# Message-passing graph layer: edge-frame tensor products, scatter-add, layer norm

A Trainium2 kernel in Tile, and a series of changes to it. Each change is traced through the code, then its result is given.

The kernel takes edges in groups of 2048. For each group it gathers source rows by indirect DMA, forms destination rows with one-hot matmuls, reflects the vector features into the edge frame (`rotate`), applies two weighted layers on TensorE, reflects the result back (`back`) and adds it into `acc` by an accumulating DMA. `windows` software-pipelines the groups: every job has an offset, group g's jobs stand at `S * g + off` with `S = 16`, and the sorted list is the order in which the code issues them. Tiles come from pools whose tags have a fixed number of slots, and the framework derives semaphores from the tiles each instruction reads and writes. A count of failed window tests picks `windows` or the plain loop `anywhere`. `layer_norm` then normalises `acc` into the output.

## The inputs

The reference program's inputs, by name, type and shape:

~~~text
x: float32 [12500, 32]
src: int32 [412500]
dst: int32 [412500]
edge_attr_10: float32 [412500, 10]
edge_attr_3: float32 [412500, 3]
edge_weight: float32 [412500]
L0_gnn_fc1_w1: float32 [10, 16]
L0_gnn_fc1_w2: float32 [16, 512]
L0_gnn_fc2_w1: float32 [10, 16]
L0_gnn_fc2_w2: float32 [16, 384]
~~~

## The kernel

This version passes the check below.

~~~python
from contextlib import ExitStack
from types import SimpleNamespace
import concourse.bass as bass
import concourse.tile as tile
from concourse import mybir
from concourse.masks import make_identity
from concourse._compat import with_exitstack
F32 = mybir.dt.float32
BF16 = mybir.dt.bfloat16
I32 = mybir.dt.int32
AF = mybir.ActivationFunctionType
OP = mybir.AluOpType
AX = mybir.AxisListType
PSUM = bass.MemoryType.PSUM
DRAM = bass.MemoryType.DRAM
P = 128
NJ = 4
NT = 4
BE = P * NT
GE = NJ * BE
C = NJ * NT
WIN = P // NJ
CH = 8
SQRT3 = 3.0**0.5
EPS = 1e-5
@with_exitstack
def gnn(ctx, tc, a, acc):
    nc = tc.nc
    N, D = a["x"].shape
    NG = a["src"].shape[1] // C
    H = 16
    nt, nv, ns, ng, sy = nc.tensor, nc.vector, nc.scalar, nc.gpsimd, nc.sync
    const = ctx.enter_context(tc.tile_pool(name="const", bufs=1))
    dram = ctx.enter_context(tc.tile_pool(name="dram", bufs=1, space=DRAM))
    ident = const.tile([P, P], F32, name="ident")
    make_identity(nc, ident)
    negI = const.tile([P, P], BF16, name="negI")
    nv.tensor_scalar_mul(negI, ident, -1.0)
    r1 = const.tile([P, 4, 4, 8], F32, name="r1")
    nv.memset(r1, 0.0)
    for k in range(4):
        nv.tensor_reduce(r1[:, k, k, :], ident.rearrange("p (h w) -> p w h", w=8), AX.X, OP.add)
    jk = const.tile([P, NJ, 4], F32, name="jk")
    nv.tensor_reduce(jk, ident.rearrange("p (j k u) -> p j k u", j=NJ, k=4), AX.X, OP.add)
    jm = const.tile([P, NJ], F32, name="jm")
    nv.tensor_reduce(jm, jk, AX.X, OP.add)
    r2 = const.tile([P, 2, 2, 2, NJ, 4], F32, name="r2")
    nv.memset(r2, 0.0)
    for w in range(2):
        nv.tensor_add(r2[:, 0, w, w, :, 0], jk[:, :, 0], jk[:, :, 1])
        nv.tensor_copy(r2[:, 0, w, w, :, 1], jk[:, :, 2])
        nv.tensor_copy(r2[:, 0, w, w, :, 2], jk[:, :, 3])
        nv.tensor_add(r2[:, 1, w, w, :, 0], jk[:, :, 0], jk[:, :, 1])
        nv.tensor_add(r2[:, 1, w, w, :, 1], jk[:, :, 2], jk[:, :, 3])
    perm = const.tile([P, NJ, 2, 2, 8], F32, name="perm")
    for q in range(2):
        nv.tensor_copy(perm[:, :, q], ident.rearrange("p (j q k u) -> p j q k u", j=NJ, q=2, k=2)[:, :, 0])
    iota_i = const.tile([P, P], I32, name="iota_i")
    ng.iota(iota_i, pattern=[[1, P]], base=0, channel_multiplier=0)
    iota = const.tile([P, P], F32, name="iota")
    nv.tensor_copy(iota, iota_i)
    lane_i = const.tile([P, 1], I32, name="lane_i")
    ng.iota(lane_i, pattern=[[0, 1]], base=0, channel_multiplier=1)
    lane = const.tile([P, 1], F32, name="lane")
    nv.tensor_copy(lane, lane_i)
    nlane = const.tile([P, 1], F32, name="nlane")
    nv.tensor_copy(nlane, lane)
    for j in range(1, NJ):
        nv.scalar_tensor_tensor(nlane, jm[:, j:j + 1], -float(WIN * j), nlane, op0=OP.mult, op1=OP.add)
    lower = const.tile([P, P], F32, name="lower")
    ng.memset(lower, 1.0)
    ng.affine_select(lower, lower, pattern=[[-1, P]], compare_op=OP.is_ge, fill=0.0, base=0, channel_multiplier=1)
    spare = const.tile([P, 1], F32, name="spare")
    nv.tensor_scalar(spare, lane, float(N), None, op0=OP.add)
    w1bd = const.tile([NJ * 10, 2, H, NJ], F32, name="w1bd")
    wt = const.tile([96, 4, P], BF16, name="wt")
    wl = const.tile([P, 8, 2, 4, 8], BF16, name="wl")
    idx_g = const.tile([P, NG], I32, name="idx_g")
    idx_s = const.tile([P, NG], I32, name="idx_s")
    nw0 = const.tile([P, NG], F32, name="nw0")
    nwoff = const.tile([P, NG], F32, name="nwoff")
    d0 = const.tile([P, NG, NJ], F32, name="d0")
    stray = const.tile([1, 1], I32, name="stray")
    sy.dma_start(acc[0:N, :], a["x"])
    with tc.tile_pool(name="pre", bufs=1) as pre:
        zero = pre.tile([P, D], F32, name="zero")
        nv.memset(zero, 0.0)
        sy.dma_start(acc[N:N + P, :], zero)
        nv.memset(w1bd, 0.0)
        w1t = pre.tile([NJ * 10, 2, H], F32, name="w1t")
        for j in range(NJ):
            for l, w in enumerate((a["fc1_w1"], a["fc2_w1"])):
                sy.dma_start(w1t[j * 10:(j + 1) * 10, l, :], w)
        nv.tensor_scalar_mul(w1t, w1t, 1.0 / 10.0**0.5)
        jten = pre.tile([NJ * 10, NJ], F32, name="jten")
        nv.tensor_reduce(jten, ident[:NJ * 10, :NJ * 10].rearrange("p (j e) -> p j e", e=10), AX.X, OP.add)
        for j in range(NJ):
            nv.tensor_mul(w1bd[:, :, :, j], w1t, jten[:, j:j + 1, None].to_broadcast([NJ * 10, 2, H]))
        def parts(dst, w, shape, tag):
            d = pre.tile(shape, F32, name=f"d{tag}")
            nv.tensor_copy(dst[:, 0], w)
            nv.tensor_sub(d, w, dst[:, 0])
            nv.tensor_copy(dst[:, 1], d)
            nv.tensor_sub(d, d, dst[:, 1])
            nv.tensor_copy(dst[:, 2], d)
        a1 = 1.0 / 32.0**0.5
        wa = pre.tile([16, 4, H, 8], F32, name="wa")
        for ty in range(4):
            sy.dma_start(wa[:, ty], a["fc1_w2"][:, ty * 128:(ty + 1) * 128].rearrange("h (u w) -> u h w", w=8))
        nv.tensor_scalar_mul(wa, wa, 0.25 * a1)
        nv.tensor_scalar_mul(wa[:, 2], wa[:, 2], SQRT3)
        wap = pre.tile([16, 3, 4, P], BF16, name="wap")
        parts(wap, wa.rearrange("u t h w -> u t (h w)"), [16, 4, P], "a")
        was = dram.tile([4, 16, 3, P], BF16, name="was")
        for ty in range(4):
            sy.dma_start(was[ty], wap[:, :, ty, :])
        for ty in range(4):
            b = 0
            for n in (3, 2, 1):
                sy.dma_start(wt[b:b + 16 * n, ty, :], was[ty, :, 0:n, :])
                b += 16 * n
        wb = pre.tile([H, 6, 8, 8], F32, name="wb")
        sy.dma_start(wb.rearrange("h t u w -> h (t u w)"), a["fc2_w2"])
        nv.tensor_scalar_mul(wb, wb, 0.25 * 0.25)
        nv.tensor_scalar_mul(wb[:, 4], wb[:, 4], SQRT3)
        wr = pre.tile([H, 8, 2, 4, 8], F32, name="wr")
        for q, kinds in enumerate(((0, 1, 5, 5), (2, 3, 4, 5))):
            for k, ty in enumerate(kinds):
                nv.tensor_copy(wr[:, :, q, k, :], wb[:, ty].rearrange("h u w -> h w u"))
        wbp = pre.tile([H, 3, 512], BF16, name="wbp")
        parts(wbp, wr.rearrange("h w q k u -> h (w q k u)"), [H, 512], "b")
        wbs = dram.tile([H, 3, 512], BF16, name="wbs")
        sy.dma_start(wbs, wbp)
        b = 0
        wlf = wl.rearrange("p w q k u -> p (w q k u)")
        for n in (3, 3, 2):
            sy.dma_start(wlf[b:b + 16 * n, :], wbs[:, 0:n, :])
            b += 16 * n
        w0 = pre.tile([P, NG], F32, name="w0")
        woff = pre.tile([P, NG], F32, name="woff")
        drow = pre.tile([P, NG, NT, NJ], I32, name="drow")
        sy.dma_start(drow.rearrange("p g t j -> p (g t j)"), a["dst"][0:1, :].to_broadcast([P, NG * C]))
        nv.tensor_copy(d0, drow[:, :, 0, :])
        nv.tensor_scalar_mul(w0, d0[:, :, 0], jm[:, 0:1])
        for j in range(1, NJ):
            nv.scalar_tensor_tensor(w0, d0[:, :, j], jm[:, j:j + 1], w0, op0=OP.mult, op1=OP.add)
        nv.tensor_scalar(w0, w0, nlane, None, op0=OP.add)
        nv.tensor_sub(woff, w0, d0[:, :, 0])
        nv.tensor_scalar_mul(nw0, w0, -1.0)
        nv.tensor_scalar_mul(nwoff, woff, -1.0)
        nv.tensor_scalar(idx_g, w0, float(N - 1), None, op0=OP.min)
        nv.tensor_scalar(idx_s, d0[:, :, 0], lane, None, op0=OP.add)
        dall = pre.tile([P, NG, NT, NJ], I32, name="dall")
        sy.dma_start(dall.rearrange("p g t j -> p (g t j)"), a["dst"])
        dlf = pre.tile([P, NG, NT, NJ], F32, name="dlf")
        nv.tensor_copy(dlf, dall)
        nv.tensor_sub(dlf, dlf, d0[:, :, None, :].to_broadcast([P, NG, NT, NJ]))
        lim = pre.tile([P, 4], F32, name="lim")
        nv.tensor_reduce(lim[:, 0:1], dlf.rearrange("p g t j -> p (g t j)"), AX.X, OP.max)
        nv.tensor_reduce(lim[:, 1:2], woff, AX.X, OP.max)
        nv.tensor_reduce(lim[:, 2:3], dlf.rearrange("p g t j -> p (g t j)"), AX.X, OP.min)
        nv.tensor_reduce(lim[:, 3:4], woff, AX.X, OP.min)
        nv.tensor_scalar(lim[:, 0:1], lim[:, 0:1], WIN - 0.5, None, op0=OP.is_gt)
        nv.tensor_scalar(lim[:, 1:2], lim[:, 1:2], P - 0.5, None, op0=OP.is_gt)
        nv.tensor_scalar(lim[:, 2:4], lim[:, 2:4], -0.5, None, op0=OP.is_lt)
        one = pre.tile([P, 1], F32, name="one")
        nv.memset(one, 1.0)
        with tc.tile_pool(name="pre_ps", bufs=1, space=PSUM) as pps:
            pl = pps.tile([1, 4], F32, name="pl")
            nt.matmul(pl, one, lim, start=True, stop=True)
            out_of = pre.tile([1, 1], F32, name="out_of")
            nv.tensor_reduce(out_of, pl, AX.X, OP.add)
            nv.tensor_copy(stray, out_of)
    def stages(w, ps, dr):
        def chunk(q, n, g0):
            c = n * C
            tb = w.tile([P, CH, 7 * C], F32, name="tb", bufs=2)
            si = w.tile([P, CH * C], I32, name="si", bufs=2)
            v = w.tile([P, 3, CH * C], F32, name="v", bufs=1)
            sq = w.tile([P, 3, CH * C], F32, name="sq", bufs=1)
            n2 = w.tile([P, CH * C], F32, name="n2", bufs=1)
            y = w.tile([P, CH * C], F32, name="y", bufs=1)
            z = w.tile([P, CH * C], F32, name="z", bufs=1)
            q["tb"], q["si"] = tb, si
            n2, y, z = n2[:, :c], y[:, :c], z[:, :c]
            r = tb[:, :n, 0:48].rearrange("p g (k c) -> p k g c", k=3)
            rz = tb[:, :n, 32:48]
            sg = tb[:, :n, 80:96]
            def by_group(x):
                return x.rearrange("p (g c) -> p g c", c=C)
            sy.dma_start(v[:, :, :c], a["vec"][:, :, bass.ds(g0 * C, c)])
            sy.dma_start(tb[:, :n, 96:112], by_group(a["weight"][:, bass.ds(g0 * C, c)]))
            sy.dma_start(si[:, :c], a["src"][:, bass.ds(g0 * C, c)])
            yield
            ns.activation(sq[:, :, :c], v[:, :, :c], AF.Square)
            yield
            ng.tensor_add(n2, sq[:, 0, :c], sq[:, 1, :c])
            yield
            ng.tensor_add(n2, n2, sq[:, 2, :c])
            yield
            ns.activation(z, n2, AF.Sqrt)
            yield
            nv.reciprocal(y, z)
            yield
            ng.tensor_mul(z, n2, y)
            yield
            ng.tensor_mul(z, z, y)
            yield
            nv.tensor_scalar(z, z, -0.5, 1.5, op0=OP.mult, op1=OP.add)
            yield
            ng.tensor_mul(y, y, z)
            yield
            ng.tensor_mul(r, v[:, :, :c].rearrange("p k (g c) -> p k g c", c=C),
                          by_group(y)[:, None].to_broadcast([P, 3, n, C]))
            yield
            nv.tensor_scalar(sg, rz, 0.0, 2.0, op0=OP.is_ge, op1=OP.mult)
            nv.tensor_scalar(sg, sg, -1.0, None, op0=OP.add)
            yield
            ng.tensor_mul(by_group(z), sg, rz)
            yield
            nv.tensor_scalar(z, z, 1.0, None, op0=OP.add)
            nv.reciprocal(y, z)
            yield
            ng.tensor_mul(tb[:, :n, 48:80].rearrange("p g (k c) -> p k g c", k=2), r[:, 0:2],
                          by_group(y)[:, None].to_broadcast([P, 2, n, C]))
        def views(t):
            tb = t["q"]["tb"][:, t["i"], :]
            t["r"] = tb[:, 0:48].rearrange("p (k c) -> p k c", k=3)
            t["p"] = tb[:, 48:80].rearrange("p (k c) -> p k c", k=2)
            t["s"] = tb[:, 80:96]
            t["n"] = tb[:, 96:112]
        def start(t):
            g = t["g"]
            t["xg"] = w.tile([P, C, 2, D], F32, name="xg", bufs=2)
            xw = t["xw"] = w.tile([P, D], F32, name="xw", bufs=3)
            ng.indirect_dma_start(out=xw, out_offset=None, in_=a["x"],
                                  in_offset=bass.IndirectOffsetOnAxis(ap=idx_g[:, g:g + 1], axis=0))
        def gather(t, c):
            i = t["i"] * C + c
            ng.indirect_dma_start(out=t["xg"][:, c, 0, :], out_offset=None, in_=a["x"],
                                  in_offset=bass.IndirectOffsetOnAxis(ap=t["q"]["si"][:, i:i + 1], axis=0))
        def load(t):
            g = t["g"]
            em = t["em"] = w.tile([NJ * 10, BE], F32, name="em", bufs=2)
            sy.dma_start(em, a["emb"][g])
            dt = t["dt"] = w.tile([P, BE], I32, name="dt", bufs=2)
            for j in range(NJ):
                sy.dma_start(dt[j * WIN:(j + 1) * WIN, :], a["dst_t"][g, j:j + 1, :].to_broadcast([WIN, BE]))
        def is_zero(x, y, bias):
            ns.activation(x, y, AF.Abs, bias=bias)
            ns.activation(x, x, AF.Relu, bias=1.0, scale=-1.0)
        def onehot(t):
            g = t["g"]
            oh = t["oh"] = w.tile([P, BE], F32, name="oh", bufs=1)
            is_zero(oh, t["dt"], nw0[:, g:g + 1])
            bd = t["bd"] = w.tile([P, NJ, D], F32, name="bd", bufs=1)
            ng.tensor_mul(bd, t["xw"][:, None, :].to_broadcast([P, NJ, D]), jm[:, :, None].to_broadcast([P, NJ, D]))
        def dest(t):
            px = ps.tile([P, NT, NJ * D], F32, name="px", tag="misc", bufs=2)
            for k in range(NT):
                nt.matmul(px[:, k, :], t["oh"][:, k * P:(k + 1) * P], t["bd"].rearrange("p j d -> p (j d)"), start=True, stop=True)
            ns.activation(t["xg"][:, :, 1, :], px.rearrange("p t (j d) -> p (t j) d", j=NJ), AF.Copy)
        def places(t):
            po = ps.tile([P, NT, P], F32, name="pt", tag="misc", bufs=2)
            for k in range(NT):
                nt.matmul(po[:, k, :], t["oh"][:, k * P:(k + 1) * P], ident, is_transpose=True, start=(k == 0), stop=True,
                          skip_group_check=True)
            oe = t["oe"] = w.tile([P, C, WIN], F32, name="oe", bufs=6)
            ns.activation(oe.rearrange("p c n -> p (c n)"), po.rearrange("p t q -> p (t q)"), AF.Copy)
        def rotate(t, n):
            xg = t["xg"]
            xt = xg.rearrange("p (t j) s d -> p t j s d", t=NT)
            if n == 0:
                t["fe"] = w.tile([P, NT, 4, 2, 8, NJ], F32, name="fe", bufs=2)
                t["m"] = w.tile([P, 3, C * 2, 8], F32, name="m", bufs=1)
            fe, m = t["fe"], t["m"]
            def kind(k):
                return fe[:, :, k].rearrange("p t s u j -> p t j s u")
            al = kind(1).rearrange("p t j s u -> p t j (s u)")
            dd = m[:, 0]
            ddt = dd.rearrange("p (t j s) u -> p t j (s u)", t=NT, s=2)
            ddc = dd.rearrange("p (c s) u -> p c (s u)", s=2)
            pd = m[:, 1:3].rearrange("p k (c s) u -> p k c (s u)", s=2)
            if n == 0:
                ns.activation(kind(0), xt[:, :, :, :, 0:8], AF.Copy)
                for s in range(2):
                    nv.tensor_mul(m.rearrange("p k (c s) u -> p k c s u", s=2)[:, :, :, s],
                                  xg[:, :, s, 8:32].rearrange("p c (k u) -> p k c u", k=3),
                                  t["r"][:, :, :, None].to_broadcast([P, 3, C, 8]))
            elif n == 1:
                nv.tensor_add(m[:, 0], m[:, 0], m[:, 1])
            elif n == 2:
                nv.tensor_add(al, ddt, m[:, 2].rearrange("p (t j s) u -> p t j (s u)", t=NT, s=2))
            elif n == 3:
                nv.tensor_mul(dd.rearrange("p (c s) u -> p c s u", s=2), xg[:, :, :, 24:32],
                              t["s"][:, :, None, None].to_broadcast([P, C, 2, 8]))
            elif n == 4:
                nv.tensor_add(ddt, ddt, al)
            elif n == 5:
                nv.tensor_mul(pd, ddc[:, None].to_broadcast([P, 2, C, 16]), t["p"][:, :, :, None].to_broadcast([P, 2, C, 16]))
            else:
                k = n - 6
                nv.tensor_sub(kind(2 + k), xt[:, :, :, :, 8 + 8 * k:16 + 8 * k],
                              m[:, 1 + k].rearrange("p (t j s) u -> p t j s u", t=NT, s=2))
        def split(pt, f3, lo, k, func=AF.Copy, scale=1.0):
            if k:
                nt.matmul(pt[lo:, :], negI[lo:, lo:], f3[lo:, k - 1, :], start=False, stop=True, skip_group_check=True)
            if func == AF.Copy:
                ns.activation(f3[lo:, k, :], pt[lo:, :], AF.Copy)
            else:
                ns.activation(f3[lo:, k, :], pt[lo:, :], func, scale=scale if k < 2 else 1.0)
        def feat(t, kp, k):
            fe = t["fe"]
            if k == 0:
                t["pf"] = pf = ps.tile([P, BE], F32, name="pf", tag="misc", bufs=2)
                for i in range(NT):
                    src = fe[:, i, 2 * kp:2 * kp + 2].rearrange("p k s u j -> p (k s u j)")
                    nt.matmul(pf[:, i * P:(i + 1) * P], src, ident, is_transpose=True, start=(i == 0), stop=True, skip_group_check=True)
                t["f3"] = w.tile([P, 3, BE], BF16, name="f3", bufs=2)
            split(t["pf"], t["f3"], 0, k)
            if k == 2:
                sc = t["sc", kp] = dr.tile([3, P, BE], BF16, name=f"sc{kp}")
                sy.dma_start(sc.rearrange("a l n -> l a n"), t["f3"])
        def stack(t, kd):
            sc = t["sc", kd // 2]
            k = kd % 2
            st = t["st", kd] = w.tile([96, NJ, BE], BF16, name=f"st{kd}", bufs=2)
            b = 0
            for part, rep in enumerate((3, 2, 1)):
                src = sc[part, k * 64:(k + 1) * 64, :].rearrange("(i j) n -> i (j n)", j=NJ)
                sy.dma_start(st[b:b + 16 * rep].rearrange("p j n -> p (j n)"), src[:, None, :].to_broadcast([16, rep, NJ * BE]))
                b += 16 * rep
        def hidden(t, k):
            if k == 0:
                ph = t["ph"] = ps.tile([P, BE], F32, name="ph", tag="misc", bufs=2)
                nt.matmul(ph, w1bd.rearrange("p l h j -> p (l h j)"), t["em"], start=True, stop=True)
                t["h3"] = w.tile([P, 3, BE], BF16, name="h3", bufs=1)
            split(t["ph"], t["h3"], 64, k, AF.Relu, 1.0 - 2.0**-8)
            if k == 0:
                h1 = w.tile([64, BE], F32, name="h1", bufs=1)
                ns.activation(h1, t["ph"][0:64, :], AF.Relu)
                s1 = t["s1"] = dr.tile([64, BE], F32, name="s1")
                sy.dma_start(s1, h1)
            if k == 2:
                s2 = t["s2"] = dr.tile([3, 64, BE], BF16, name="s2")
                sy.dma_start(s2.rearrange("a l n -> l a n"), t["h3"][64:128])
        def stack_h(t):
            hr = t["hr"] = w.tile([P, NJ, BE], F32, name="hr", bufs=2)
            sy.dma_start(hr.rearrange("p j n -> p (j n)"),
                         t["s1"].rearrange("(i j) n -> i (j n)", j=NJ)[:, None, :].to_broadcast([16, 8, NJ * BE]))
            h2 = t["h2"] = w.tile([P, NJ, BE], BF16, name="h2", bufs=3)
            b = 0
            for part, rep in enumerate((3, 3, 2)):
                src = t["s2"][part].rearrange("(i j) n -> i (j n)", j=NJ)
                sy.dma_start(h2[b:b + 16 * rep].rearrange("p j n -> p (j n)"), src[:, None, :].to_broadcast([16, rep, NJ * BE]))
                b += 16 * rep
        def first_fill(t, s):
            kp, j = divmod(s, NJ)
            pw = ps.tile([P, 2, BE], F32, name="pw", tag="pw", bufs=2)
            st = [t["st", k] for k in (2 * kp, 2 * kp + 1)]
            if kp == 0:
                for q in range(2):
                    nt.matmul(pw[:, q], wt[:, 2 * q], st[0][:, j], start=True, stop=False)
                    nt.matmul(pw[:, q], wt[:, 2 * q + 1], st[1][:, j], start=False, stop=True)
            else:
                for q in range(2):
                    nt.matmul(pw[:, q], wt[:, 3], st[q][:, j], start=True, stop=True)
            t["pw1", s] = pw
        def first_mul(t, s):
            pw = t.pop(("pw1", s))
            kp, j = divmod(s, NJ)
            pr = w.tile([P, 2, BE], F32, name="p1", bufs=5)
            nv.tensor_mul(pr, pw, t["hr"][:, None, j].to_broadcast([P, 2, BE]))
            t.setdefault("p1", {})[kp, j] = pr
        def first_sum(t, k):
            if k == 0:
                t["pb"] = ps.tile([P, BE], F32, name="pb", bufs=1)
            pb = t["pb"]
            for j in range(NJ):
                nt.matmul(pb[32 * j:32 * j + 32, :], r1[:, k].rearrange("p a b -> p (a b)"), t["p1"][k // 2, j][:, k % 2],
                          start=(k == 0), stop=(k == 3))
        def between(t, k):
            if k == 0:
                g12 = t["g12"] = w.tile([P, 2, BE], F32, name="g12", bufs=2)
                ns.activation(g12[:, 0], t["pb"], AF.Copy)
            else:
                g12 = t["g12"]
                pq = ps.tile([P, BE], F32, name="pq", tag="pb", bufs=1)
                nt.matmul(pq, perm.rearrange("p a b c d -> p (a b c d)"), g12[:, 0], start=True, stop=True)
                ns.activation(g12[:, 1], pq, AF.Copy)
        WS = ((0, 2), (4, 6), (1, 3), (5, 7))
        def second_fill(t, s):
            q, m = divmod(s, 4)
            pw = ps.tile([P, 2, BE], F32, name="pw", tag="pw", bufs=2)
            for i, wi in enumerate(WS[m]):
                for j in range(NJ):
                    nt.matmul(pw[32 * j:32 * j + 32, i], wl[:, wi, q].rearrange("p k u -> p (k u)"), t["h2"][:, j], start=True, stop=True)
            t["pw2", s] = pw
        def second_mul(t, s):
            pw = t.pop(("pw2", s))
            q, m = divmod(s, 4)
            pr = w.tile([P, 2, BE], F32, name="p2", bufs=4)
            nv.tensor_mul(pr, pw, t["g12"][:, None, q].to_broadcast([P, 2, BE]))
            t.setdefault("p2", {})[q, m] = pr
        def second_sum(t, q, v):
            if v == 0:
                t["po", q] = ps.tile([P, BE], F32, name="po", bufs=1)
            po = t["po", q]
            for m in (2 * v, 2 * v + 1):
                for i, wi in enumerate(WS[m]):
                    c = wi // 2
                    nt.matmul(po[32 * c:32 * c + 32, :], r2[:, q, v].rearrange("p a b c -> p (a b c)"), t["p2"][q, m][:, i],
                              start=(v == 0), stop=(v == 1))
            if v == 1:
                if q == 0:
                    t["o"] = w.tile([P, 2, BE], F32, name="o", bufs=2)
                ns.activation(t["o"][:, q], po, AF.Copy)
        def out_t(t, q):
            pe = ps.tile([P, NT, 8, NJ, 4], F32, name="pe", tag="misc", bufs=2)
            for k in range(NT):
                nt.matmul(pe[:, k].rearrange("p w j o -> p (w j o)"), t["o"][:, q, k * P:(k + 1) * P], ident, is_transpose=True,
                          start=(k == 0), stop=True, skip_group_check=True)
            if q == 0:
                t["ms"] = w.tile([P, 5, C, 8], F32, name="ms", bufs=2)
                t["ce"] = w.tile([P, 3, C, 8], F32, name="ce", bufs=1)
                t["th"] = w.tile([P, 2, C, 8], F32, name="th", bufs=1)
            def ev(dst, o, f):
                ns.activation(dst.rearrange("p (t j) w -> p t j w", t=NT), pe[:, :, :, :, o].rearrange("p t w j -> p t j w"), f)
            if q == 0:
                ev(t["th"][:, 1], 0, AF.Tanh)
                ev(t["ce"][:, 0], 1, AF.Copy)
                ev(t["ce"][:, 1], 2, AF.Copy)
            else:
                ev(t["th"][:, 0], 0, AF.Tanh)
                ev(t["ce"][:, 2], 1, AF.Copy)
        def back(t, n):
            ce, ms = t["ce"], t["ms"]
            if n == 0:
                t["tw"] = w.tile([P, 3, C, 8], F32, name="tw", bufs=1)
                t["td"] = w.tile([P, 2, C, 8], F32, name="td", bufs=1)
            tw, td = t["tw"], t["td"]
            r, sg = t["r"], t["s"]
            if n == 0:
                nv.tensor_mul(tw[:, 0:2], ce[:, 0:2], t["p"][:, :, :, None].to_broadcast([P, 2, C, 8]))
            elif n == 1:
                nv.tensor_add(td[:, 0], tw[:, 0], tw[:, 1])
            elif n == 2:
                nv.tensor_sub(td[:, 1], td[:, 0], ce[:, 2])
            elif n == 3:
                nv.tensor_mul(tw, td[:, 1, None].to_broadcast([P, 3, C, 8]), r[:, :, :, None].to_broadcast([P, 3, C, 8]))
            elif n == 4:
                nv.tensor_sub(ms[:, 2:4], ce[:, 0:2], tw[:, 0:2])
            elif n == 5:
                nv.tensor_mul(td[:, 0], td[:, 0], sg[:, :, None].to_broadcast([P, C, 8]))
            elif n == 6:
                nv.scalar_tensor_tensor(ms[:, 4], td[:, 0], -1.0, tw[:, 2], op0=OP.mult, op1=OP.subtract)
            elif n == 7:
                nv.tensor_mul(ms[:, 0:2], t["th"], t["n"][:, None, :, None].to_broadcast([P, 2, C, 8]))
            else:
                nv.tensor_mul(ms[:, 2:5], ms[:, 2:5], ms[:, 0, None].to_broadcast([P, 3, C, 8]))
        def shift(t):
            sh = t["sh"] = w.tile([P, P], F32, name="sh", bufs=1)
            is_zero(sh, iota, nwoff[:, t["g"]:t["g"] + 1])
        def add(t, k):
            g = t["g"]
            if k == 0:
                pm = t["pm"] = ps.tile([P, 2, D], F32, name="pm", tag="misc", bufs=2)
                for i in range(NT):
                    for j in range(NJ):
                        nt.matmul(pm[32 * j:32 * j + 32, 0, :], t["oe"][:, i * NJ + j, :], t["ms"][:, 1:5, i * NJ + j, :],
                                  start=(i == 0), stop=(i == NT - 1))
                sm = t["sm"] = w.tile([P, D], F32, name="sm", bufs=2)
                ns.activation(sm, pm[:, 0, :], AF.Copy)
            elif k == 1:
                pm = t["pm"]
                nt.matmul(pm[:, 1, :], t["sh"], t["sm"], start=True, stop=True)
                tot = t["tot"] = w.tile([P, D], F32, name="tot", bufs=2)
                ns.activation(tot, pm[:, 1, :], AF.Copy)
            else:
                ng.indirect_dma_start(out=acc, out_offset=bass.IndirectOffsetOnAxis(ap=idx_s[:, g:g + 1], axis=0),
                                      in_=t["tot"], in_offset=None, compute_op=OP.add)
        def load_any(i):
            q = {}
            for _ in chunk(q, 1, i):
                pass
            t = {"g": i, "i": 0, "q": q}
            views(t)
            di = w.tile([P, C], I32, name="di")
            sy.dma_start(di, a["dst"][:, bass.ds(i * C, C)])
            em = t["em"] = w.tile([NJ * 10, BE], F32, name="em", bufs=2)
            sy.dma_start(em, a["emb"][bass.ds(i, 1)].rearrange("o e n -> (o e) n"))
            xg = t["xg"] = w.tile([P, C, 2, D], F32, name="xg", bufs=2)
            for c in range(C):
                for s, idx in enumerate((q["si"], di)):
                    ng.indirect_dma_start(out=xg[:, c, s, :], out_offset=None, in_=a["x"],
                                          in_offset=bass.IndirectOffsetOnAxis(ap=idx[:, c:c + 1], axis=0))
            t["df"] = w.tile([P, C], F32, name="df")
            nv.tensor_copy(t["df"], di)
            return t
        def add_any(t):
            df = t["df"]
            for c in range(C):
                pr = ps.tile([P, P], F32, name="pr", tag="misc")
                nt.transpose(pr, df[:, c:c + 1].to_broadcast([P, P]), ident)
                sel = w.tile([P, P], F32, name="sel")
                cnt = w.tile([P, 1], F32, name="cnt")
                nv.scalar_tensor_tensor(sel, pr, df[:, c:c + 1], lower, op0=OP.is_equal, op1=OP.mult, accum_out=cnt)
                pm = ps.tile([P, D], F32, name="pa", tag="misc")
                nt.matmul(pm, sel, t["ms"][:, 1:5, c, :], start=True, stop=True)
                tot = w.tile([P, D], F32, name="tota")
                ns.activation(tot, pm, AF.Copy)
                off = w.tile([P, 1], F32, name="off")
                nv.tensor_sub(off, spare, df[:, c:c + 1])
                nv.scalar_tensor_tensor(off, cnt, 1.5, off, op0=OP.is_gt, op1=OP.mult)
                row = w.tile([P, 1], I32, name="row")
                nv.tensor_add(row, off, df[:, c:c + 1])
                ng.indirect_dma_start(out=acc, out_offset=bass.IndirectOffsetOnAxis(ap=row, axis=0),
                                      in_=tot, in_offset=None, compute_op=OP.add)
        return SimpleNamespace(**{k: v for k, v in locals().items() if callable(v)})
    def windows(f):
        jobs = []
        def at(g, off, fn, *args):
            jobs.append((S * g + off, len(jobs), fn, args))
        S = 16
        for g in range(NG):
            if g % CH == 0:
                q = {}
                n = min(CH, NG - g)
                steps = f.chunk(q, n, g)
                for i in range(15):
                    at(g, -66 if i == 0 else -62 + 1.25 * i, next, steps, None)
            t = {"g": g, "i": g % CH, "q": q}
            at(g, -34, f.views, t)
            at(g, -46, f.start, t)
            for c in range(C):
                at(g, -45.9 + c, f.gather, t, c)
            at(g, -34, f.load, t)
            at(g, -28.5, f.onehot, t)
            at(g, -27.5, f.dest, t)
            for n in range(8):
                at(g, -25.5 + n, f.rotate, t, n)
            for k in range(3):
                at(g, -15.5 + k, f.feat, t, 0, k)
                at(g, -14.4 + k, f.hidden, t, k)
                at(g, -11.5 + k, f.feat, t, 1, k)
            for k in range(2):
                at(g, -12 + k, f.stack, t, k)
                at(g, -8 + k, f.stack, t, 2 + k)
            at(g, -10, f.stack_h, t)
            for s in range(8):
                at(g, 2 * s, f.first_mul, t, s)
                at(g, 2 * s - 1.1, f.first_fill, t, s)
                at(g, 19 + 2 * s, f.second_mul, t, s)
                at(g, 19 + 2 * s - 1.1, f.second_fill, t, s)
            for k in range(4):
                at(g, (7.3, 8.3, 15.3, 16.3)[k], f.first_sum, t, k)
                at(g, (22.3, 26.3, 30.3, 34.3)[k], f.second_sum, t, k // 2, k % 2)
            at(g, 16.4, f.between, t, 0)
            at(g, 20.3, f.between, t, 1)
            at(g, 42.5, f.out_t, t, 0)
            at(g, 43.5, f.out_t, t, 1)
            for n in range(9):
                at(g, 44.6 + n, f.back, t, n)
            at(g, 50.7, f.shift, t)
            at(g, -26.4, f.places, t)
            at(g, 55.5, f.add, t, 0)
            at(g, 56.5, f.add, t, 1)
            at(g, 58, f.add, t, 2)
        for _, _, fn, args in sorted(jobs, key=lambda j: j[:2]):
            fn(*args)
    def anywhere(f):
        with tc.For_i(0, NG, 1) as i:
            t = f.load_any(i)
            for n in range(8):
                f.rotate(t, n)
            for k in range(3):
                f.feat(t, 0, k)
            for k in range(3):
                f.feat(t, 1, k)
            for k in range(3):
                f.hidden(t, k)
            for k in range(4):
                f.stack(t, k)
            f.stack_h(t)
            for s in range(8):
                f.first_fill(t, s)
                f.first_mul(t, s)
                if s % 4 == 3:
                    f.first_sum(t, s // 4 * 2)
                    f.first_sum(t, s // 4 * 2 + 1)
            f.between(t, 0)
            f.between(t, 1)
            for s in range(8):
                f.second_fill(t, s)
                f.second_mul(t, s)
                if s % 2:
                    f.second_sum(t, s // 4, s % 4 // 2)
            f.out_t(t, 0)
            f.out_t(t, 1)
            for n in range(9):
                f.back(t, n)
            f.add_any(t)
    def pools(body):
        with ExitStack() as e:
            body(stages(e.enter_context(tc.tile_pool(name="w", bufs=2)),
                        e.enter_context(tc.tile_pool(name="ps", bufs=2, space=PSUM)),
                        e.enter_context(tc.tile_pool(name="dr", bufs=3, space=DRAM))))
    n_stray = nc.values_load(stray, min_val=0, max_val=4 * P)
    with tc.If(n_stray == 0) as cmp:
        pools(windows)
    with cmp.Else():
        pools(anywhere)
def layer_norm(tc, acc, out):
    nc = tc.nc
    N, D = out.shape
    NP = max(p for p in range(1, P + 1) if N % p == 0)
    NB = N // NP
    with tc.tile_pool(name="fin", bufs=1) as fin:
        xs = fin.tile([NP, NB, D], F32, name="xs")
        xf = xs.rearrange("p n d -> p (n d)")
        nc.sync.dma_start(xf, acc[0:N, :].rearrange("(p n) d -> p (n d)", p=NP))
        m = fin.tile([NP, NB], F32, name="m")
        nc.vector.tensor_reduce(m, xs, AX.X, OP.add)
        nc.vector.tensor_scalar_mul(m, m, 1.0 / D)
        nc.vector.tensor_sub(xs, xs, m[:, :, None].to_broadcast([NP, NB, D]))
        sq = fin.tile([NP, NB, D], F32, name="sq")
        nc.vector.tensor_mul(sq, xs, xs)
        v = fin.tile([NP, NB], F32, name="v")
        nc.vector.tensor_reduce(v, sq, AX.X, OP.add)
        nc.vector.tensor_scalar(v, v, 1.0 / D, EPS, op0=OP.mult, op1=OP.add)
        s = fin.tile([NP, NB], F32, name="s")
        y = fin.tile([NP, NB], F32, name="y")
        nc.scalar.activation(s, v, AF.Sqrt)
        nc.vector.reciprocal(y, s)
        nc.vector.tensor_mul(s, v, y)
        nc.vector.tensor_mul(s, s, y)
        nc.vector.tensor_scalar(s, s, -0.5, 1.5, op0=OP.mult, op1=OP.add)
        nc.vector.tensor_mul(y, y, s)
        nc.vector.tensor_mul(xs, xs, y[:, :, None].to_broadcast([NP, NB, D]))
        nc.sync.dma_start(out.rearrange("(p n) d -> p (n d)", p=NP), xf)
def program(tc, a, out):
    N, D = out.shape
    with tc.manual_schedule():
        with tc.tile_pool(name="acc", bufs=1, space=DRAM) as pool:
            acc = pool.tile([N + P, D], F32, name="acc")
            gnn(tc, a, acc)
            layer_norm(tc, acc, out)
def layout(x, src, dst, edge_attr_10, edge_attr_3, edge_weight,
           L0_gnn_fc1_w1, L0_gnn_fc1_w2, L0_gnn_fc2_w1, L0_gnn_fc2_w2):
    import numpy as np
    n = len(src)
    ng = -(-n // GE)
    fill = ng * GE - n
    def groups(a, last=True):
        a = np.asarray(a)
        pad = np.repeat(a[-1:], fill, 0) if last else np.zeros((fill,) + a.shape[1:], a.dtype)
        return np.concatenate([a, pad]).reshape((ng, NJ, NT, P) + a.shape[1:])
    def cols(a):
        return np.ascontiguousarray(np.moveaxis(a, (3, 0, 2, 1), (0, -3, -2, -1))).reshape(P, *a.shape[4:], -1)
    x = np.asarray(x)
    d = groups(dst)
    return {
        "x": np.ascontiguousarray(x[:, columns()]),
        "src": cols(groups(src)),
        "dst": cols(d),
        "dst_t": d.reshape(ng, NJ, BE),
        "emb": np.ascontiguousarray(groups(edge_attr_10).reshape(ng, NJ, BE, 10).swapaxes(2, 3)).reshape(ng, NJ * 10, BE),
        "vec": cols(groups(edge_attr_3)),
        "weight": cols(groups(edge_weight, False)),
        "fc1_w1": np.ascontiguousarray(L0_gnn_fc1_w1),
        "fc1_w2": np.ascontiguousarray(L0_gnn_fc1_w2),
        "fc2_w1": np.ascontiguousarray(L0_gnn_fc2_w1),
        "fc2_w2": np.ascontiguousarray(L0_gnn_fc2_w2),
    }
def columns():
    return [*range(8)] + [8 + 3 * u + k for k in range(3) for u in range(8)]
def unlayout(o):
    import numpy as np
    return np.ascontiguousarray(o[:, np.argsort(columns())])
def kernel(x, src, dst, edge_attr_10, edge_attr_3, edge_weight,
           L0_gnn_fc1_w1, L0_gnn_fc1_w2, L0_gnn_fc2_w1, L0_gnn_fc2_w2):
    import concourse.bacc as bacc
    from concourse.bass_utils import run_bass_kernel_spmd
    arrays = layout(x, src, dst, edge_attr_10, edge_attr_3, edge_weight,
                    L0_gnn_fc1_w1, L0_gnn_fc1_w2, L0_gnn_fc2_w1, L0_gnn_fc2_w2)
    nc = bacc.Bacc("TRN2", target_bir_lowering=False, num_devices=1)
    args = {name: nc.dram_tensor(name, a.shape, mybir.dt.from_np(a.dtype), kind="ExternalInput").ap()
            for name, a in arrays.items()}
    out = nc.dram_tensor("out", x.shape, F32, kind="ExternalOutput").ap()
    with tile.TileContext(nc) as tc:
        program(tc, args, out)
    return unlayout(run_bass_kernel_spmd(nc, [arrays], core_ids=[0]).results[0]["out"])
~~~

## The check

Each version is built for the chip and then run in the instruction-level simulator with its race detector on. The run must end, and the outputs must be finite and agree with the reference within bounds. A version can fail by a data race (a PSUM bank conflict among them), a semaphore race, a deadlock, NaN or inf, wrong values, a read of memory that it has not written, or a refusal by the build. The simulator fills memory that was never written with NaN and refuses most reads of bytes that still belong to an earlier tile. Tile gives a tile its slot at its first write; tiles of one tag take their slots in the order in which the code first writes them, while other ready work may be reordered; a deadlock over slots is found when the kernel is built.

## Change 1, to the kernel above

~~~diff
--- before.py
+++ after.py
@@ -441,19 +441,19 @@
             tw, td = t["tw"], t["td"]
             r, sg = t["r"], t["s"]
             if n == 0:
-                nv.tensor_mul(tw[:, 0:2], ce[:, 0:2], t["p"][:, :, :, None].to_broadcast([P, 2, C, 8]))
+                ng.tensor_mul(tw[:, 0:2], ce[:, 0:2], t["p"][:, :, :, None].to_broadcast([P, 2, C, 8]))
             elif n == 1:
-                nv.tensor_add(td[:, 0], tw[:, 0], tw[:, 1])
+                ng.tensor_add(td[:, 0], tw[:, 0], tw[:, 1])
             elif n == 2:
-                nv.tensor_sub(td[:, 1], td[:, 0], ce[:, 2])
+                ng.tensor_add(td[:, 1], td[:, 0], ce[:, 2])
             elif n == 3:
                 nv.tensor_mul(tw, td[:, 1, None].to_broadcast([P, 3, C, 8]), r[:, :, :, None].to_broadcast([P, 3, C, 8]))
             elif n == 4:
-                nv.tensor_sub(ms[:, 2:4], ce[:, 0:2], tw[:, 0:2])
+                nv.tensor_add(ms[:, 2:4], ce[:, 0:2], tw[:, 0:2])
             elif n == 5:
                 nv.tensor_mul(td[:, 0], td[:, 0], sg[:, :, None].to_broadcast([P, C, 8]))
             elif n == 6:
-                nv.scalar_tensor_tensor(ms[:, 4], td[:, 0], -1.0, tw[:, 2], op0=OP.mult, op1=OP.subtract)
+                nv.tensor_add(ms[:, 4], td[:, 0], tw[:, 2])
             elif n == 7:
                 nv.tensor_mul(ms[:, 0:2], t["th"], t["n"][:, None, :, None].to_broadcast([P, 2, C, 8]))
             else:
~~~

The change moves the first three steps of `back` from the vector engine to GPSIMD and replaces the subtractions in steps 2, 4 and 6 with additions. Two things are to be checked: whether the additions yield the same `ms[:, 2:5]` given the signs of `t["p"]`, `t["s"]` and `ce` as produced, and whether every `tw`, `td` and `ce` operand of the GPSIMD steps is in SBUF and ordered against the vector steps.

`chunk` turns `z` into `sg * rz` plus 1, which is 1 + |rz|, so its reciprocal `y` is positive and `t["p"]`, the product of `r[:, 0:2]` and `y`, has the sign of r. `t["s"]` is +1 or -1, and `ev` copies `ce` with `AF.Copy`. Write c for `ce[:, 0:2]`, a for `ce[:, 2]` and d for p·c.

The kernel computes c - r(d - a) in `ms[:, 2:4]` and -s·d - rz(d - a) in `ms[:, 4]`. With the additions these become c + r(d + a) and s·d + rz(d + a). The terms in a agree, but every term in d has changed sign. `ms[:, 2:4]` is off by 2·r·d and `ms[:, 4]` by 2(s + rz)d, where |s + rz| = 1 + |rz| is at least 1.

`tw`, `td`, `ce` and `tb` come from pool `w`, which is in SBUF, and step 3 on the vector engine waits on the GPSIMD writer of `td[:, 1]` through the derived semaphores. The engines and their order are fine; the vector columns of the messages are wrong.

Verdict: it gives wrong values.

Result: the version gave wrong values.

~~~text
output 0 (12500, 32): relative error 6.304e-02 (under 2e-2 is asked for); farthest at (2193, 10): 0.7408552169799805 for -0.7210072875022888
~~~

## Change 2, to the kernel above

~~~diff
--- before.py
+++ after.py
@@ -422,8 +422,8 @@
                           start=(k == 0), stop=True, skip_group_check=True)
             if q == 0:
                 t["ms"] = w.tile([P, 5, C, 8], F32, name="ms", bufs=2)
-                t["ce"] = w.tile([P, 3, C, 8], F32, name="ce", bufs=1)
-                t["th"] = w.tile([P, 2, C, 8], F32, name="th", bufs=1)
+                t["ce"] = w.tile([P, 3, C, 8], F32, name="ce", bufs=2)
+                t["th"] = w.tile([P, 2, C, 8], F32, name="th", bufs=2)
             def ev(dst, o, f):
                 ns.activation(dst.rearrange("p (t j) w -> p t j w", t=NT), pe[:, :, :, :, o].rearrange("p t w j -> p t j w"), f)
             if q == 0:
@@ -530,42 +530,42 @@
                 for i in range(15):
                     at(g, -66 if i == 0 else -62 + 1.25 * i, next, steps, None)
             t = {"g": g, "i": g % CH, "q": q}
-            at(g, -34, f.views, t)
-            at(g, -46, f.start, t)
+            at(g, -42, f.views, t)
+            at(g, -41, f.start, t)
             for c in range(C):
-                at(g, -45.9 + c, f.gather, t, c)
-            at(g, -34, f.load, t)
-            at(g, -28.5, f.onehot, t)
-            at(g, -27.5, f.dest, t)
+                at(g, -40.9 + c, f.gather, t, c)
+            at(g, -33, f.load, t)
+            at(g, -24.5, f.onehot, t)
+            at(g, -21.5, f.dest, t)
+            at(g, -19.8, f.places, t)
             for n in range(8):
-                at(g, -25.5 + n, f.rotate, t, n)
+                at(g, -19.5 + n, f.rotate, t, n)
             for k in range(3):
-                at(g, -15.5 + k, f.feat, t, 0, k)
-                at(g, -14.4 + k, f.hidden, t, k)
-                at(g, -11.5 + k, f.feat, t, 1, k)
+                at(g, -18.4 + k, f.hidden, t, k)
+                at(g, -15.6 + 2 * k, f.feat, t, 0, k)
+                at(g, (-10.4, -9.4, -7.4)[k], f.feat, t, 1, k)
             for k in range(2):
-                at(g, -12 + k, f.stack, t, k)
-                at(g, -8 + k, f.stack, t, 2 + k)
-            at(g, -10, f.stack_h, t)
+                at(g, -9.5 + k, f.stack, t, k)
+                at(g, -4.5 + k, f.stack, t, 2 + k)
+            at(g, -14, f.stack_h, t)
             for s in range(8):
                 at(g, 2 * s, f.first_mul, t, s)
                 at(g, 2 * s - 1.1, f.first_fill, t, s)
                 at(g, 19 + 2 * s, f.second_mul, t, s)
                 at(g, 19 + 2 * s - 1.1, f.second_fill, t, s)
             for k in range(4):
-                at(g, (7.3, 8.3, 15.3, 16.3)[k], f.first_sum, t, k)
-                at(g, (22.3, 26.3, 30.3, 34.3)[k], f.second_sum, t, k // 2, k % 2)
-            at(g, 16.4, f.between, t, 0)
-            at(g, 20.3, f.between, t, 1)
-            at(g, 42.5, f.out_t, t, 0)
-            at(g, 43.5, f.out_t, t, 1)
+                at(g, (7.3, 9.3, 15.3, 17.3)[k], f.first_sum, t, k)
+                at(g, (22.3, 27.3, 30.3, 35.3)[k], f.second_sum, t, k // 2, k % 2)
+            at(g, 17.4, f.between, t, 0)
+            at(g, 21.4, f.between, t, 1)
+            at(g, 28.6, f.out_t, t, 0)
+            at(g, 40.2, f.out_t, t, 1)
             for n in range(9):
-                at(g, 44.6 + n, f.back, t, n)
-            at(g, 50.7, f.shift, t)
-            at(g, -26.4, f.places, t)
-            at(g, 55.5, f.add, t, 0)
-            at(g, 56.5, f.add, t, 1)
-            at(g, 58, f.add, t, 2)
+                at(g, 41.4 + 0.85 * n, f.back, t, n)
+            at(g, 48.7, f.shift, t)
+            at(g, 50.3, f.add, t, 0)
+            at(g, 51.5, f.add, t, 1)
+            at(g, 53, f.add, t, 2)
         for _, _, fn, args in sorted(jobs, key=lambda j: j[:2]):
             fn(*args)
     def anywhere(f):
~~~

The change gives `ce` and `th` two buffers each and moves many jobs in `windows` to new offsets, with `out_t` for `q == 0` much earlier. Two things are to be checked: whether each PSUM tile of tag `misc` is finished with before the tile that takes its slot is first written, and whether two slots of `ce` and `th` cover the span from `out_t` to the last read in `back`.

Folded by `S = 16`, the first writes of tag `misc` stand at 0.4 (`pf`), 2.3 (`pm`), 5.6 (second `pf`), 8.2 (`pe`, `q == 1`), 10.5 (`px`), 12.2 (`pt`), 12.6 (`pe`, `q == 0`) and 13.6 (`ph`). `pf` is last used at 4.4 and 8.6, `pm` at 3.5 and `ph` at 15.6; `px`, `pt` and `pe` are read within the call that writes them. Never more than two are live, so `bufs=2` always has a slot whose reads were issued earlier.

`out_t` first writes `ce` and `th` at 28.6 and completes them at 40.2, before `back` starts at 41.4. Step 4 reads `ce` last at 44.8 and step 7 reads `th` last at 47.35. The next group's tiles come at 44.6 and take the second slot; the group after that comes at 60.6, past both reads.

Tag `pb` has one slot: `pb` is read at 17.4, `pq` is written and read at 21.4, and the next group's `pb` comes at 23.3. Tag `p1` has five slots: the later `first_sum` steps, at 9.3 and 17.3, still come before the sixth tile at 10 and at 18. Tag `p2` never has more than three of its four in use. Of the loads, `xg` is last read at -12.5 and its slot is taken again at -8.9, and `hr` is last read at 14 and its slot is taken again at 18. Each of these slots is free when its turn arrives.

Verdict: it passes the check.

Result: the version passed the check.

## Change 3, on top of change 2

~~~diff
--- before.py
+++ after.py
@@ -557,11 +557,11 @@
                 at(g, (7.3, 9.3, 15.3, 17.3)[k], f.first_sum, t, k)
                 at(g, (22.3, 27.3, 30.3, 35.3)[k], f.second_sum, t, k // 2, k % 2)
             at(g, 17.4, f.between, t, 0)
-            at(g, 21.4, f.between, t, 1)
+            at(g, 24.3, f.between, t, 1)
             at(g, 28.6, f.out_t, t, 0)
-            at(g, 40.2, f.out_t, t, 1)
+            at(g, 37.2, f.out_t, t, 1)
             for n in range(9):
-                at(g, 41.4 + 0.85 * n, f.back, t, n)
+                at(g, 38.6 + 0.9 * n, f.back, t, n)
             at(g, 48.7, f.shift, t)
             at(g, 50.3, f.add, t, 0)
             at(g, 51.5, f.add, t, 1)
~~~

The change issues the second `between` step later, at 24.3, and the second `out_t` and the `back` steps earlier. Two things are to be checked: whether the second `out_t` still follows the last `second_sum` and fits the order of tag `misc`, and whether the single slot of tag `pb` is free for `pq` at its new place relative to the next group's `first_sum`.

The last `second_sum` of a group stands at 35.3 and copies `po` into `t["o"][:, 1]`; `out_t` for `q == 1` now reads it at 37.2. Folded by `S = 16`, its `pe` falls at 5.2, when `pf` had its last read at 4.4 and `pm` at 3.5. Tag `misc` has a slot, and this place holds.

Tag `pb` has `bufs=1`. The next group's `first_sum` first writes its `pb` at 16 + 7.3 = 23.3, ahead of `pq` at 24.3, so `pq` waits for that `pb`. It is given back after `between` step 0 at 33.4, behind the sums at 31.3 and 33.3. Those need the product of `first_mul` with s = 7, whose `pw` is first written at 28.9.

Ahead of it in tag `pw`, `bufs=2`, stand this group's `second_fill` tiles for s = 4 at 25.9 and s = 5 at 27.9. Their `second_mul` reads `t["g12"][:, None, q]` with q = 1, which only the copy of `pq` writes. The one `pb` slot and the two `pw` slots wait for each other, and the circle is closed.

Verdict: it deadlocks.

Result: the version deadlocked.

~~~text
DeadlockException: Deadlock detected!
Tile pq_965 (needed by I-966, InstMatmult from kernel.py::389) is waiting for a slot of tag 'pb' of pool 'ps' (bufs=1); all of that tag's slots are held by pb_937.
Tile xg_1281 (needed by I-1288, InstDMACopy from kernel.py::240) is waiting for a slot of tag 'xg' (without tag= or offset=, a tile's tag is its name) of pool 'w' (bufs=2); all of that tag's slots are held by xg_672, xg_929.
If the tiles on a line above must be live at the same time, raise bufs= for their tag or give some of them another tag.
  line 690, in kernel: with tile.TileContext(nc) as tc:
~~~

## Change 4, on top of change 2

~~~diff
--- before.py
+++ after.py
@@ -422,8 +422,8 @@
                           start=(k == 0), stop=True, skip_group_check=True)
             if q == 0:
                 t["ms"] = w.tile([P, 5, C, 8], F32, name="ms", bufs=2)
-                t["ce"] = w.tile([P, 3, C, 8], F32, name="ce", bufs=2)
-                t["th"] = w.tile([P, 2, C, 8], F32, name="th", bufs=2)
+                t["ce"] = w.tile([P, 3, C, 8], F32, name="ce", bufs=1)
+                t["th"] = w.tile([P, 2, C, 8], F32, name="th", bufs=1)
             def ev(dst, o, f):
                 ns.activation(dst.rearrange("p (t j) w -> p t j w", t=NT), pe[:, :, :, :, o].rearrange("p t w j -> p t j w"), f)
             if q == 0:
@@ -538,8 +538,8 @@
             at(g, -24.5, f.onehot, t)
             at(g, -21.5, f.dest, t)
             at(g, -19.8, f.places, t)
-            for n in range(8):
-                at(g, -19.5 + n, f.rotate, t, n)
+            for n in range(5):
+                at(g, -19.5 + 1.5 * n, f.rotate, t, n)
             for k in range(3):
                 at(g, -18.4 + k, f.hidden, t, k)
                 at(g, -15.6 + 2 * k, f.feat, t, 0, k)
@@ -571,7 +571,7 @@
     def anywhere(f):
         with tc.For_i(0, NG, 1) as i:
             t = f.load_any(i)
-            for n in range(8):
+            for n in range(5):
                 f.rotate(t, n)
             for k in range(3):
                 f.feat(t, 0, k)
~~~

The change returns `ce` and `th` to one buffer each and issues `rotate` for five steps instead of eight, in both `windows` and `anywhere`. Two things are to be checked: whether the five steps write every part of `fe` that `feat` reads, and whether the `back` reads of `ce` and `th` are issued before the next group's `out_t` first writes those slots.

In `rotate`, step 0 writes `kind(0)`, step 2 writes `kind(1)` through `al`, step 5 writes `pd`, and the `else` branch with `k = n - 6` writes `kind(2 + k)`. `range(5)` issues n = 0 to 4, so `dd` is finished at n = 4 and then multiplied by nothing. `feat(t, 1, 0)` at -10.4 transposes `fe[:, i, 2 * kp:2 * kp + 2]` with kp = 1, which is kinds 2 and 3. No instruction of the group has written them.

Whatever those bytes hold, it is not x minus p times `dd`. They pass through `st` 2 and 3 and `first_sum` steps 2 and 3 into `g12[:, 0]`, and the columns of `r2` built from `jk[:, :, 2]` and `jk[:, :, 3]` carry them into `ce[:, 0]` and `ce[:, 1]`. `anywhere` loses the same steps.

With one slot, the next group's `out_t` at 44.6 waits for `back` step 7 at 47.35 to read `th`. The vector jobs up to there read nothing that an activation issued after 44.6 writes, so this wait ends. The vector columns of the output are wrong.

Verdict: it gives wrong values.

Result: the version gave wrong values.

~~~text
output 0 (12500, 32): relative error 5.975e-01 (under 2e-2 is asked for); farthest at (974, 8): 2.598217725753784 for -2.928067445755005
~~~

## Change 5, to the kernel above

~~~diff
--- before.py
+++ after.py
@@ -422,8 +422,8 @@
                           start=(k == 0), stop=True, skip_group_check=True)
             if q == 0:
                 t["ms"] = w.tile([P, 5, C, 8], F32, name="ms", bufs=2)
-                t["ce"] = w.tile([P, 3, C, 8], F32, name="ce", bufs=1)
-                t["th"] = w.tile([P, 2, C, 8], F32, name="th", bufs=1)
+                t["ce"] = w.tile([P, 3, C, 8], F32, name="ce", bufs=2)
+                t["th"] = w.tile([P, 2, C, 8], F32, name="th", bufs=2)
             def ev(dst, o, f):
                 ns.activation(dst.rearrange("p (t j) w -> p t j w", t=NT), pe[:, :, :, :, o].rearrange("p t w j -> p t j w"), f)
             if q == 0:
@@ -441,11 +441,11 @@
             tw, td = t["tw"], t["td"]
             r, sg = t["r"], t["s"]
             if n == 0:
-                nv.tensor_mul(tw[:, 0:2], ce[:, 0:2], t["p"][:, :, :, None].to_broadcast([P, 2, C, 8]))
+                ng.tensor_mul(tw[:, 0:2], ce[:, 0:2], t["p"][:, :, :, None].to_broadcast([P, 2, C, 8]))
             elif n == 1:
-                nv.tensor_add(td[:, 0], tw[:, 0], tw[:, 1])
+                ng.tensor_add(td[:, 0], tw[:, 0], tw[:, 1])
             elif n == 2:
-                nv.tensor_sub(td[:, 1], td[:, 0], ce[:, 2])
+                ng.tensor_add(td[:, 1], td[:, 0], ce[:, 2])
             elif n == 3:
                 nv.tensor_mul(tw, td[:, 1, None].to_broadcast([P, 3, C, 8]), r[:, :, :, None].to_broadcast([P, 3, C, 8]))
             elif n == 4:
~~~

The change gives `ce` and `th` two buffers each, moves the first three `back` steps to GPSIMD, and makes step 2 an addition. Two things are to be checked: whether the GPSIMD steps touch only SBUF operands and stay ordered with the vector steps that reuse `tw` and `td`, and whether `td[:, 1]` holds the value that steps 3, 4 and 6 of `back` expect.

Step 0 on GPSIMD reads `ce[:, 0:2]` and `t["p"]`, a view of `tb`, and writes `tw[:, 0:2]`; steps 1 and 2 read `tw`, `td` and `ce[:, 2]`. All of them come from pool `w` in SBUF, so GPSIMD's missing PSUM port does not matter, and each value stays in its own partition. Step 3 on the vector engine reads `td[:, 1]` and overwrites `tw`; both edges cross engines and get derived semaphores. The second slot of `ce` and `th` only adds room. This place holds.

Write c for `ce[:, 0:2]`, a for `ce[:, 2]` and d for p·c. Step 2 now leaves d + a in `td[:, 1]`, and step 3 scales it by r into `tw`. Step 4 is still `nv.tensor_sub(ms[:, 2:4], ce[:, 0:2], tw[:, 0:2])`, which gives c - r·d - r·a where the kernel gives c - r·d + r·a. Step 6 still subtracts `tw[:, 2]`, giving -s·d - rz·d - rz·a.

In all three components the axial output a enters with its sign reversed, an error of 2·r·a. The vector part of every message is wrong.

Verdict: it gives wrong values.

Result: the version gave wrong values.

~~~text
output 0 (12500, 32): relative error 1.791e-01 (under 2e-2 is asked for); farthest at (9559, 8): -0.38123655319213867 for 2.29229998588562
~~~

## Change 6, on top of change 2

~~~diff
--- before.py
+++ after.py
@@ -441,11 +441,11 @@
             tw, td = t["tw"], t["td"]
             r, sg = t["r"], t["s"]
             if n == 0:
-                nv.tensor_mul(tw[:, 0:2], ce[:, 0:2], t["p"][:, :, :, None].to_broadcast([P, 2, C, 8]))
+                ng.tensor_mul(tw[:, 0:2], ce[:, 0:2], t["p"][:, :, :, None].to_broadcast([P, 2, C, 8]))
             elif n == 1:
-                nv.tensor_add(td[:, 0], tw[:, 0], tw[:, 1])
+                ng.tensor_add(td[:, 0], tw[:, 0], tw[:, 1])
             elif n == 2:
-                nv.tensor_sub(td[:, 1], td[:, 0], ce[:, 2])
+                ng.tensor_add(td[:, 1], td[:, 0], ce[:, 2])
             elif n == 3:
                 nv.tensor_mul(tw, td[:, 1, None].to_broadcast([P, 3, C, 8]), r[:, :, :, None].to_broadcast([P, 3, C, 8]))
             elif n == 4:
@@ -538,8 +538,8 @@
             at(g, -24.5, f.onehot, t)
             at(g, -21.5, f.dest, t)
             at(g, -19.8, f.places, t)
-            for n in range(8):
-                at(g, -19.5 + n, f.rotate, t, n)
+            for n in range(5):
+                at(g, -19.5 + 1.5 * n, f.rotate, t, n)
             for k in range(3):
                 at(g, -18.4 + k, f.hidden, t, k)
                 at(g, -15.6 + 2 * k, f.feat, t, 0, k)
@@ -571,7 +571,7 @@
     def anywhere(f):
         with tc.For_i(0, NG, 1) as i:
             t = f.load_any(i)
-            for n in range(8):
+            for n in range(5):
                 f.rotate(t, n)
             for k in range(3):
                 f.feat(t, 0, k)
~~~

The change moves the first three `back` steps to GPSIMD with an addition in step 2, and issues five `rotate` steps, spaced 1.5 apart, instead of eight. Two things are to be checked: whether `td[:, 1]` holds the value that the later `back` steps expect, and whether the five `rotate` steps write all four kinds of `fe` before `feat` reads them.

Write c for `ce[:, 0:2]`, a for `ce[:, 2]` and d for p·c. Step 2 now stores d + a in `td[:, 1]`, and step 3 scales it by r into `tw`. Steps 4 and 6 still subtract `tw`, so `ms[:, 2:5]` receives -r·a where the version it starts from gives +r·a. The operands are all in pool `w`, in SBUF, and semaphores order the two engines; the sign alone is a fault, an error of 2·r·a.

`rotate` writes `kind(0)` at n = 0, `kind(1)` at n = 2, and kinds 2 and 3 only in its `else` branch, at n = 6 and 7. `range(5)` stops at n = 4, with the last step at -13.5. `feat(t, 1, 0)` at -10.4 transposes `fe[:, i, 2 * kp:2 * kp + 2]` with kp = 1, two kinds that nothing in the group has written.

This second fault is met first: it stands at -10.4 and spoils `st` 2 and 3, `g12[:, 0]` and hence `ce[:, 0]` and `ce[:, 1]`, while the sign enters at `back` step 2, at 43.1. Both land in `ms[:, 2:5]`, so the vector columns added into `acc` are wrong.

Verdict: it gives wrong values.

Result: the version gave wrong values.

~~~text
output 0 (12500, 32): relative error 6.195e-01 (under 2e-2 is asked for); farthest at (974, 8): 2.8083908557891846 for -2.928067445755005
~~~
